# A change to a kernel

A Trainium2 kernel in raw Bass. Each change is traced through the code before it is run; then its result is given, and at the end why.

## The inputs

The reference program's inputs, by name, type and shape:

~~~text
x: float32 [16, 512, 128]
adj: float32 [512, 512]
L0_gnn_Wg0: float32 [128, 128]
L0_gnn_bg0: float32 [128]
L0_gnn_Wg1: float32 [128, 128]
L0_gnn_bg1: float32 [128]
L0_gnn_Wih: float32 [4, 512, 128]
L0_gnn_Whh: float32 [4, 512, 128]
L0_gnn_bih: float32 [4, 512]
L0_gnn_bhh: float32 [4, 512]
L1_gnn_alpha_train: float32 [512]
L1_gnn_w: float32 [128, 128]
L1_gnn_d: float32 [128]
L1_gnn_fc_in_w: float32 [128, 128]
L1_gnn_fc_in_b: float32 [128]
L2_gnn_W1: float32 [128, 128]
L2_gnn_b1: float32 [128]
L2_gnn_W2: float32 [128, 128]
L2_gnn_b2: float32 [128]
L3_gnn_W_lin: float32 [128, 128]
L3_gnn_W_val: float32 [128, 128]
L3_gnn_a: float32 [4, 32]
L3_gnn_W_out: float32 [128, 128]
L3_gnn_src: int32 [256]
L3_gnn_dst: int32 [256]
~~~

## The kernel

This version passes the check below. Parts that the changes do not touch are left out, as marked.

~~~python
from contextlib import ExitStack
import concourse.bass as bass
from concourse import mybir
F32 = mybir.dt.float32
I32 = mybir.dt.int32
ALU = mybir.AluOpType
ACT = mybir.ActivationFunctionType
AX = mybir.AxisListType
ds = bass.ds
P = 128
N = 512
C = N // P
B = 16
D = 128
TINY = 1e-30
HOUSE = N - 2
class Link:
    def __init__(self, eng, sem, lag=0):
        self.eng, self.sem, self.lag, self.n = eng, sem, lag, 0
# ... lines 20 to 24 left out
    def start(self, ins):
        self.n += 1
        ins.then_inc(self.sem, 1)
    def wait(self, back=0):
# ... lines 29 to 40 left out
def take(eng, sem, n=1):
# ... lines 42 to 48 left out
    def sem(name):
        return ctx.enter_context(nc.semaphore(name))
    return sb, ps, sem
def laplacian(nc, k, adj, x):
    with ExitStack() as ctx:
        sb, ps, sem = allocators(nc, ctx)
# ... lines 55 to 67 left out
        pool_link = sem("lap_pool_link")
        block = ctx.enter_context(nc.Block())
        @block.sync
        def _(sp):
            sp.dma_start(k.adj[:], adj.rearrange("(c p) m -> p c m", p=P)).then_inc(adj_loaded, 16)
            for c in range(C):
                sp.dma_start(k.x[:, c], x[:, c * P:(c + 1) * P, :].rearrange("b p d -> p b d")).then_inc(k.x_loaded, 16)
        @block.gpsimd
        def _(pool):
            link = Link(pool, pool_link)
            link(pool.memset(k.ones[:], 1.0))
            pool.affine_select(out=k.ident[:], in_=k.ones[:], compare_op=ALU.is_equal, fill=0.0, base=0,
                               pattern=[[-1, P]], channel_multiplier=1).then_inc(consts, 1)
            pool.iota(k.iota[:], pattern=[[1, N]], base=0, channel_multiplier=0,
                      allow_small_or_imprecise_dtypes=True).then_inc(consts, 1)
            pool.iota(k.node[:], pattern=[[P, C]], base=0, channel_multiplier=1,
                      allow_small_or_imprecise_dtypes=True).then_inc(consts, 1)
        @block.tensor
        def _(pe):
            pe.wait_ge(adj_loaded, 16)
            pe.wait_ge(consts, 3)
            for c in range(C):
                if c >= 2:
                    pe.wait_ge(turn_used, c - 1)
                for r in range(C):
                    last = pe.transpose(turned[:, c % 2, r * P:(r + 1) * P],
                                        k.adj[:, r, c * P:(c + 1) * P], k.ident[:])
                last.then_inc(turn_ready, 1)
            pe.wait_ge(diag_ready, C)
            for c in range(C):
                last = pe.matmul(dinv_row[:, c * P:(c + 1) * P], k.ones[:], dsel[:, c, :], start=True, stop=True)
            last.then_inc(row_ready, 1)
        @block.scalar
        def _(act):
            act.wait_ge(deg_ready, 1)
            act.activation(sums[:, 5, :], sums[:, 4, :], ACT.Sqrt).then_inc(root_ready, 1)
        @block.vector
        def _(dve):
            link = Link(dve, dve_link)
# ... lines 107 to 119 left out
            link(dve.tensor_tensor(deg, deg, diag, ALU.subtract))
            link(dve.tensor_scalar(good, deg, 0.0, None, ALU.is_gt))
            link(dve.tensor_tensor(deg, deg, good, ALU.mult))
            link(dve.tensor_tensor(deg, deg, good, ALU.subtract))
# ... lines 124 to 140 left out
            for c in range(C):
                here = k.neg[:, c, c * P:(c + 1) * P]
                link(dve.scalar_tensor_tensor(out=here, in0=k.ident[:], scalar=tmp[:, c:c + 1], in1=here,
                                              op0=ALU.mult, op1=ALU.add))
NB = 32
DELTA = 2.0 ** -50
def tridiagonal(nc, k):
    with ExitStack() as ctx:
        sb, ps, sem = allocators(nc, ctx)
        BF16 = mybir.dt.bfloat16
        PARTS = 3
# ... lines 152 to 154 left out
        below = sb("below", [P, C, N])
        first = sb("first", [P, C, N])
        vwv = sb("vwv", [P, C, NB + 3, 4])
        x_parts = sb("x_parts", [P, C, PARTS], BF16)
        x_rest = sb("x_rest", [P, C])
# ... lines 160 to 165 left out
        corr_ae = sb("corr_ae", [P, 2, C])
        v_y_ae = sb("v_y_ae", [P, 2, C, PARTS + 1])
        y = sb("y", [P, C])
        inv_mask = sb("inv_mask", [P, C])
        vt_half = sb("vt_half", [P, C])
        v = sb("v", [P, C])
        x_scaled = sb("x_scaled", [P, C])
        y_scaled = sb("y_scaled", [P, C])
        side = sb("side", [P, C])
# ... lines 175 to 177 left out
        tiny = sb("tiny", [P, 1])
        off_panel = sb("off_panel", [P, NB])
# ... lines 180 to 187 left out
        set_up = sem("set_up")
        dve_did = sem("tri_dve_did")
        opened = sem("panel_opened")
        norm_ready = sem("norm_ready2")
        coef_ready = sem("coef_ready")
        row_ready = sem("row_ready2")
        product_ready = sem("product_ready")
        dot_ready = sem("dot_ready")
        root_ready = sem("root_ready2")
        e_ready = sem("e_ready")
        column_ready = sem("column_ready")
        vt_ready = sem("vt_ready")
        half_ready = sem("half_ready")
        turned_ready = sem("turned_ready")
        sides_ready = sem("sides_ready")
        change_ready = sem("change_ready")
# ... lines 204 to 209 stand in the diff
        panels = [(p, p * NB, min(NB, HOUSE - p * NB), p * NB // P) for p in range(N // NB)]
        pos = {}
        def window(c, start, steps):
# ... lines 213 to 228 stand in the diff
            def mark(ins, *name):
                did[0] += 1
                ins.then_inc(dve_did, 1)
                pos[name] = did[0]
            def after(*name):
                dve.wait_ge(dve_did, pos[name])
            def after_all():
                dve.wait_ge(dve_did, did[0])
            dve.wait_ge(set_up, 5)
            mark(dve.memset(vwv[:], 0.0), "clear")
            mark(dve.memset(v_y_ae[:], 0.0), "clear")
            mark(dve.tensor_scalar(A[:], k.neg[:], -1.0, None, ALU.mult), "A")
            after("clear")
            mark(dve.tensor_copy(vwv[:, :, 0, 2], first[:, :, 0]), "e", 0)
            after("A")
            mark(dve.tensor_tensor(y_scaled[:], A[:, :, 0], below[:, :, 0], ALU.mult), "x masked")
            after("x masked")
            mark(dve.scalar_tensor_tensor(out=vwv[:, :, 0, 1], in0=vwv[:, :, 0, 2], scalar=DELTA, in1=y_scaled[:],
                                          op0=ALU.mult, op1=ALU.add), "x", 0)
            mark(dve.scalar_tensor_tensor(out=x_parts[:, :, 0], in0=vwv[:, :, 0, 2], scalar=DELTA, in1=y_scaled[:],
                                          op0=ALU.mult, op1=ALU.add), "x0")
            after("x0")
            mark(dve.tensor_tensor(xx[:], vwv[:, :, 0, 1:3].rearrange("p c t -> p t c"),
                                   vwv[:, :, 0, 1].unsqueeze(1).broadcast_to([P, 2, C]), ALU.mult), "xx")
            mark(dve.tensor_tensor(x_rest[:], vwv[:, :, 0, 1], x_parts[:, :, 0], ALU.subtract), "x_rest")
            mark(dve.tensor_tensor(x_parts[:, :, 1], vwv[:, :, 0, 1], x_parts[:, :, 0], ALU.subtract), "x1")
            after("x1")
            mark(dve.tensor_tensor(x_parts[:, :, 2], x_rest[:], x_parts[:, :, 1], ALU.subtract), "x2", 0)
            mark(dve.tensor_reduce(xx_sum[:], xx[:], AX.X, ALU.add), "xx", 0)
            after_all()
            dve.sem_clear(dve_did)
            did[0] = 0
            dve.nop().then_inc(opened, 1)
            def split(p, c0):
# ... lines 263 to 265 left out
                n_casts = sum(2 * (C - pc0) for pp, _, _, pc0 in panels if pp < p and pc0 < C - 1)
                for i, r in enumerate(range(c0, C)):
                    dve.wait_ge(cast_ready, n_casts + i + 1)
                    mark(dve.tensor_tensor(rest[:, r, o:N], A[:, r, o:N], parts[:, 0, r, o:N], ALU.subtract), "rest", p, r)
                for i, r in enumerate(range(c0, C)):
                    dve.wait_ge(cast_ready, n_casts + (C - c0) + i + 1)
                    mark(dve.tensor_tensor(parts[:, 2, r, o:N], rest[:, r, o:N], parts[:, 1, r, o:N], ALU.subtract),
                         "split", p)
            def step(j, row, c0, last):
                n = C - c0
                here, there = j % 2, 1 - j % 2
                x, e = vwv[:, c0:C, here, 1], vwv[:, c0:C, here, 2]
                x_next, e_next = vwv[:, c0:C, there, 1], vwv[:, c0:C, there, 2]
                s, alpha = norm_of(n)[:, 0:1], norm_of(n)[:, 1:2]
                nb, h = off_panel[:, j:j + 1], tau_panel[:, j:j + 1]
                mask = below[:, c0:C, row + 1]
                corr, ae = corr_ae[:, 0, c0:C], corr_ae[:, 1, c0:C]
                w = vwv[:, c0:C, 2 + j, 1]
                def scaled(out, by):
                    return dve.tensor_tensor(out.rearrange("p c (j t) -> p c j t", t=2), vwv[:, c0:C, 2:2 + j, 0:2],
                                             by.rearrange("p (j t) -> p j t", t=2).unsqueeze(1).broadcast_to([P, n, j, 2]),
# ... lines 287 to 293 left out
                mark(dve.tensor_scalar(sgn, alpha, 0.0, 0.5, ALU.is_ge, ALU.subtract), "sgn")
# ... lines 295 to 297 left out
                after("q")
                mark(dve.scalar_tensor_tensor(out=q2, in0=q, scalar=s, in1=root[:], op0=ALU.mult, op1=ALU.add), "q2")
                if j:
                    after("prod_e")
                else:
                    dve.wait_ge(panel_kept, row // NB)
                mark(dve.tensor_reduce(ae, prod_e[:, c0:C, 0:1 + 2 * j], AX.X, ALU.add), "ae", row)
                after("q2")
                mark(dve.tensor_tensor(nb, q2, sgn, ALU.mult), "nb")
                after("nb")
                mark(dve.scalar_tensor_tensor(out=h, in0=nb, scalar=alpha, in1=s, op0=ALU.mult, op1=ALU.add), "h")
                mark(dve.scalar_tensor_tensor(out=v[:, c0:C], in0=e, scalar=nb, in1=x, op0=ALU.mult, op1=ALU.add), "v")
                dve.wait_ge(e_ready, row + 1)
                mark(dve.reciprocal(inv_nb, nb), "inv_nb")
                after("h")
                mark(dve.reciprocal(tau, h), "tau", row)
                if j:
                    dve.wait_ge(coef_ready, row - row // NB)
                    mark(scaled(prod[:, c0:C, 0:2 * j], coef[:, 0:2 * j]), "prod")
                    after("prod")
                    mark(dve.tensor_reduce(corr, prod[:, c0:C, 0:2 * j], AX.X, ALU.add), "corr")
                else:
                    mark(dve.memset(corr, 0.0), "corr")
                after("corr")
                if n > 1:
                    mark(dve.tensor_tensor(v_y_ae[:, :, c0:C, PARTS], corr_ae[:, :, c0:C],
                                           v[:, c0:C].unsqueeze(1).broadcast_to([P, 2, n]), ALU.mult), "v_corr_ae")
                    dve.wait_ge(product_ready, row + 1)
                    mark(dve.tensor_tensor(v_y_ae[:, 0, c0:C, 0:PARTS], product[:, c0:C, :],
                                           v[:, c0:C].unsqueeze(2).broadcast_to([P, n, PARTS]), ALU.mult), "v_y")
                    mark(dve.tensor_reduce(y[:, c0:C], product[:, c0:C, :], AX.X, ALU.add), "y_base")
                    after("v_y")
                    mark(dve.tensor_reduce(pp_sum[:], v_y_ae[:, :, c0:C, :].rearrange("p t c i -> p t (c i)"), AX.X, ALU.add),
                         "pp", row)
# ... lines 332 to 351 stand in the diff
                after("y_kept")
# ... lines 353 to 358 stand in the diff
                mark(dve.scalar_tensor_tensor(out=k2, in0=nb, scalar=v2, in1=v1, op0=ALU.mult, op1=ALU.add), "k2")
                if n >= 3:
# ... lines 361 to 381 stand in the diff
                                           x_next.unsqueeze(2).unsqueeze(3).broadcast_to([P, n, j + 1, 2]), ALU.mult), "on_pairs")
                    after("on_pairs")
                    mark(dve.tensor_reduce(on_pairs_sum[:, 0:2 * j + 2], on_pairs[:, c0:C, 0:2 * j + 2].rearrange("p c f -> p f c"),
                                           AX.X, ALU.add), "on_pairs", row + 1)
            changed = 0
            for p, base, steps, c0 in panels:
                o = c0 * P
                if p == 0:
                    split(0, 0)
                for j in range(steps):
                    step(j, base + j, c0, j == steps - 1)
# ... lines 393 to 398 stand in the diff
                dve.nop().then_inc(opened, 1)
                for r in range(c0, C):
                    changed += 1
                    dve.wait_ge(change_ready, changed)
                    mark(dve.tensor_tensor(A[:, r, o:N], A[:, r, o:N], change[:, r, o:N], ALU.add), "changed", p + 1, r)
                if p + 1 < len(panels):
                    split(p + 1, panels[p + 1][3])
            after_all()
            for c in range(C):
                mark(dve.tensor_tensor(first[:, c, 0:P], A[:, c, c * P:(c + 1) * P], k.ident[:], ALU.mult), "diag")
            after("diag")
            mark(dve.tensor_scalar(first[:, 0, P:2 * P], k.ident[:], A[:, C - 1, N - 2:N - 1], None, ALU.mult), "last")
            after("last")
            dve.nop().then_inc(set_up, 1)
            dve.wait_ge(set_up, 7)
            dve.wait_ge(panel_kept, len(panels))
# ... lines 415 to 420 stand in the diff
                n = C - c0
                if n >= 3:
                    pe.matmul(norm_of(n), k.ones[:], xx_sum[:], start=True, stop=True).then_inc(norm_ready, 1)
                    return
                for c in range(c0, C):
                    last = pe.matmul(norm_of(n), vwv[:, c, j % 2, 1:2].broadcast_to([P, P]), vwv[:, c, j % 2, 1:3],
                                     start=(c == c0), stop=(c == C - 1))
                last.then_inc(norm_ready, 1)
            def coefs(j, c0):
                if c0 == C - 1:
                    pe.matmul(coef[:, 0:2 * j].rearrange("p (j t) -> p j t", t=2), vwv[:, c0, j % 2, 1:2].broadcast_to([P, P]),
                              vwv[:, c0, 2:2 + j, 1:3], start=True, stop=True).then_inc(coef_ready, 1)
                else:
                    pe.matmul(coef[:, 0:2 * j], k.ones[:], on_pairs_sum[:, 0:2 * j], start=True, stop=True)\
                        .then_inc(coef_ready, 1)
            def row_of(row, j, c0):
                c = (row + 1) // P
                pe.matmul(row_e[:, 0:2 * j].rearrange("p (j t) -> p j t", t=2), vwv[:, c, j % 2, 2:3].broadcast_to([P, P]),
                          vwv[:, c, 2:2 + j, 1:3], start=True, stop=True).then_inc(row_ready, 1)
            def products(c0):
                if c0 == C - 1:
                    last = pe.matmul(product[:, c0, 0:1], A[:, c0, c0 * P:N], vwv[:, c0, x_slot, 1:2],
                                     start=True, stop=True)
                else:
                    for r in range(c0, C):
                        for c in range(c0, C):
                            for i in range(PARTS):
                                last = pe.matmul(product[:, r, 0:PARTS], parts[:, i, c, r * P:(r + 1) * P], x_parts[:, c, :],
# ... lines 449 to 451 left out
            pe.wait_ge(opened, 1)
            for p, base, steps, c0 in panels:
                n = C - c0
                for j in range(steps):
                    row = base + j
# ... lines 457 to 459 left out
                        pe.wait_ge(vt_ready, row)
                    if n <= 2:
                        if j:
                            pe.wait_ge(dve_did, pos["x", row])
                        norm(j, c0)
                    if j:
                        pe.wait_ge(dve_did, pos["w", row - 1])
                        row_of(row, j, c0)
                    if n >= 3:
                        if j:
                            pe.wait_ge(dve_did, pos["xx", row])
                        norm(j, c0)
                        if j:
                            pe.wait_ge(dve_did, pos["on_pairs", row])
# ... lines 474 to 481 stand in the diff
                            pe.wait_ge(dve_did, pos["on_pairs", row])
                        coefs(j, c0)
                    if n > 1:
                        pe.wait_ge(dve_did, pos["pp", row])
                        pe.matmul(totals[:, 0:2], k.ones[:], pp_sum[:], start=True, stop=True).then_inc(dot_ready, 1)
                    else:
                        pe.wait_ge(dve_did, pos["pp", row])
                        pe.matmul(totals[:, 0:2], v[:, c0:C].broadcast_to([P, P]), corr_ae[:, :, c0], start=True, stop=True)\
                            .then_inc(dot_ready, 1)
                o = c0 * P
                pe.wait_ge(vt_ready, base + steps)
                pe.wait_ge(dve_did, pos["w", base + steps - 1])
                for i in range(2):
                    for c in range(c0, C):
                        last = pe.transpose(change[0:4 * steps, i, c * P:(c + 1) * P], window(c, i, steps), k.ident[:])
                last.then_inc(turned_ready, 1)
                pe.wait_ge(sides_ready, 2 * (p + 1))
                for r in range(c0, C):
                    pe.matmul(change[:, r, o:N], vw_t[0:4 * steps, r * P:(r + 1) * P], wv_t[0:4 * steps, o:N],
                              start=True, stop=True).then_inc(change_ready, 1)
                pe.wait_ge(opened, p + 2)
            pe.wait_ge(set_up, 6)
            for c in range(C):
                pe.matmul(change[:, 0, c * P:(c + 1) * P], k.ones[:], first[:, c, 0:P], start=True, stop=True)
            pe.matmul(change[:, 1, 0:P], k.ones[:], first[:, 0, P:2 * P], start=True, stop=True).then_inc(set_up, 1)
        @block.scalar
        def _(act):
            def casts(p, c0, where):
# ... lines 510 to 512 left out
                for r in range(c0, C):
                    if p:
                        act.wait_ge(dve_did, pos["changed", p, r])
                    act.copy(parts[:, 0, r, o:N], A[:, r, o:N]).then_inc(cast_ready, 1)
                for r in range(c0, C):
                    act.wait_ge(dve_did, pos["rest", p, r])
                    act.copy(parts[:, 1, r, o:N], rest[:, r, o:N]).then_inc(cast_ready, 1)
            act.wait_ge(set_up, 5)
            act.wait_ge(opened, 1)
            for p, base, steps, c0 in panels:
                n = C - c0
                casts(p, c0, None)
                for j in range(steps):
                    row = base + j
                    if j == 0:
                        if n == 1:
                            act.wait_ge(dve_did, pos["changed", p, C - 1])
                        act.copy(prod_e[:, c0:C, 0], A[:, c0:C, row + 1]).then_inc(column_ready, 1)
                    act.wait_ge(norm_ready, row + 1)
                    act.activation(root[:], norm_of(n)[:, 0:1], ACT.Sqrt, bias=tiny[:]).then_inc(root_ready, 1)
                    act.copy(vwv[:, c0:C, 1 - j % 2, 2], first[:, c0:C, row + 1]).then_inc(e_ready, 1)
                    act.wait_ge(dve_did, pos["tau", row])
                    act.activation(vwv[:, c0:C, 2 + j, 0:3:2], v[:, c0:C].unsqueeze(2).broadcast_to([P, n, 2]), ACT.Copy,
                                   scale=tau).then_inc(vt_ready, 1)
                    act.wait_ge(vt_ready, row + 1)
                    act.activation(vt_half[:, c0:C], vwv[:, c0:C, 2 + j, 0], ACT.Copy, scale=0.5).then_inc(half_ready, 1)
                    if j + 1 < steps:
                        act.wait_ge(dve_did, pos["ae", row])
                        act.copy(prod_e[:, c0:C, 0], A[:, c0:C, row + 2]).then_inc(column_ready, 1)
                act.wait_ge(turned_ready, p + 1)
                act.copy(wv_t[0:4 * steps, c0 * P:N], change[0:4 * steps, 1, c0 * P:N]).then_inc(sides_ready, 1)
                act.activation(k.off[:, base:base + steps], off_panel[:, 0:steps], ACT.Copy, scale=-1.0)
                act.copy(k.tau[:, base:base + steps], tau_panel[:, 0:steps])
                act.copy(k.refl[:, c0:C, base:base + steps], vwv[:, c0:C, 2:2 + steps, 0])
                act.wait_ge(opened, p + 2)
                act.drain().then_inc(panel_kept, 1)
ROUNDS = 4
CUTS = 15
BLOCK = 8
SPLITS = (N // 32, N // 16, N // 8, N // 4, N // 2)
def eigenvalues(nc, k):
    L = C * CUTS
# ... lines 555 to 557 left out
    with ExitStack() as ctx:
        sb, ps, sem = allocators(nc, ctx)
# ... lines 560 to 564 left out
        steps = sb("steps", [P, CUTS])
# ... lines 566 to 578 left out
        whole = sb("whole", [P, 1])
# ... lines 580 to 597 left out
        set_up = sem("eig_set_up")
        dve_link = sem("eig_dve_link")
        block = ctx.enter_context(nc.Block())
        flat = cut[:].rearrange("p g j -> p (g j)")
        @block.scalar
        def _(act):
            act.nop().then_inc(poly_free, 2)
            with act.Fori(0, (1 + ROUNDS) * H // BLOCK // 2) as _:
                for b in range(2):
                    take(act, poly_full)
                    take(act, sign_free)
                    act.activation(sign[:, b], poly[:, b, :, 1:BLOCK + 2, :], ACT.Sign).then_inc(sign_full, 1)
                    act.drain().then_inc(poly_free, 1)
                    take(act, both_full)
                    take(act, agree_free)
                    act.activation(agree[:], both[:, :, 0:BLOCK * L], ACT.Abs).then_inc(agree_full, 1)
        @block.tensor
        def _(pe):
            pe.nop().then_inc(sign_free, 2)
            pe.nop().then_inc(agree_free, 1)
            pe.wait_ge(set_up, 2)
            def rows_of(b, way, s):
                return sign[:, b, way, s:s + BLOCK, :].rearrange("p s l -> p (s l)")
            def sweep():
                take(pe, total_clear)
                pe.matmul(total[:], identb[:], zero[:], start=True, stop=True, skip_group_check=True)
                with pe.Fori(0, H // BLOCK // 2) as _:
                    for b in range(2):
                        take(pe, sign_full)
                        for way in range(2):
                            here = both[:, way, 0:BLOCK * L]
                            pe.matmul(here, identb[:], rows_of(b, way, 0), start=True, stop=False)
# ... lines 630 to 648 left out
        def _(dve):
            link = Link(dve, dve_link)
            dve.memset(zero[:], 0.0).then_inc(set_up, 1)
            dve.tensor_copy(identb[:], k.ident[:]).then_inc(set_up, 1)
# ... lines 653 to 754 left out
def diffusion_terms(nc, k):
    dt = 1.0 / STEPS
    from math import comb
    with ExitStack() as ctx:
        sb, ps, sem = allocators(nc, ctx)
# ... lines 760 to 766 left out
        S, q, M = k.S, k.M, k.M
# ... lines 768 to 771 left out
        block = ctx.enter_context(nc.Block())
        ready = [0]
        @block.vector
        def _(dve):
# ... lines 776 to 780 left out
            for c in range(C):
                here = slice(c * P, (c + 1) * P)
# ... lines 783 to 810 left out
        def _(act):
            act.activation(half[:], k.alpha[:], ACT.Sigmoid).then_inc(sig, 1)
        @block.tensor
        def _(pe):
            pe.wait_ge(dve_link, ready[1])
            pe.matmul(bank[:, 0, 0:D], k.sq_t[:, 0, :], scaled[:], start=True, stop=True).then_inc(pe_done, 1)
            for j in range(2, STEPS + 1):
                pe.wait_ge(dve_link, ready[j])
                pe.matmul(bank[:, j % 2, 0:D], W[:], power[:, j - 1, :], start=True, stop=True).then_inc(pe_done, 1)
            pe.wait_ge(dve_link, ready[STEPS + 2])
            for i in range(STEPS + 1):
                pe.matmul(bank[:, 2 + i // 4, (i % 4) * D:(i % 4 + 1) * D], k.w[:, 4, :], pi[:, i, :], start=True, stop=True)
                last = pe.matmul(bank[0:1, 5 + i // 4, (i % 4) * D:(i % 4 + 1) * D], k.cols[:, 33:34], pi[:, i, :],
                                 start=True, stop=True)
            last.then_inc(pe_done, 1)
def vectors_and_diffusion(nc, k):
    with ExitStack() as ctx:
        sb, ps, sem = allocators(nc, ctx)
# ... lines 829 to 840 left out
        gam, mask = k.adj, k.u
# ... lines 842 to 851 left out
        block = ctx.enter_context(nc.Block())
        @block.gpsimd
        def _(pool):
            pool.wait_ge(top_ready, 1)
            pool.partition_all_reduce(one[:, 1:2], one[:, 0:1], P, bass.bass_isa.ReduceOp.max).then_inc(tops_ready, 1)
# ... lines 857 to 885 left out
        def _(pe):
            for n, step in enumerate(ORDER):
                kind, i = step[0], step[1]
                here = bank[:, n % 8, :]
                first = max(n - 7, needed(step) + 1)
                if first > 0:
                    pe.wait_ge(free, first)
# ... lines 893 to 908 left out
                elif kind == "bias":
                    for nt in range(C):
                        there = here[:, nt * D:(nt + 1) * D]
# ... lines 912 to 918 left out
                else:
# ... lines 920 to 924 left out
                    if g < 2:
                        pe.wait_ge(free, max(first, place[q, g + 1, 0] + 1))
# ... lines 927 to 940 left out
        def _(act):
            for n, step in enumerate(ORDER):
                kind, i = step[0], step[1]
                here = bank[:, n % 8, :]
# ... lines 945 to 954 left out
                elif kind == "sum":
                    to, here = sums[:, i, :], here[0:1, :]
                elif kind == "bias":
                    to = bias[:, i % 2, :, :].rearrange("p c d -> p (c d)")
                else:
                    q, g, nt = step
                    to, here = held(q, g, nt), here.rearrange("p (b d) -> p b d", d=D)
                act.copy(to, here).then_inc(free, 1)
        @block.vector
        def _(dve):
# ... lines 965 to 1025 left out
            tol, se, ae = one[:, 2:3], one[:, 3:4], one[:, 4:5]
# ... lines 1027 to 1074 left out
def back_transform(nc, k):
    LEVELS = 7
    with ExitStack() as ctx:
        sb, ps, sem = allocators(nc, ctx)
# ... lines 1079 to 1091 left out
        block = ctx.enter_context(nc.Block())
        @block.gpsimd
        def _(pool):
            pool.affine_select(out=upper[:], in_=k.ones[:], compare_op=ALU.is_gt, fill=0.0, base=0,
                               pattern=[[1, P]], channel_multiplier=-1).then_inc(consts, 1)
# ... lines 1097 to 1193 left out
def load(nc, k, ins):
    with ExitStack() as ctx:
        sb, ps, sem = allocators(nc, ctx)
# ... lines 1197 to 1204 left out
        pool_link = sem("load_pool_link")
        vec = sem("vectors_loaded")
        block = ctx.enter_context(nc.Block())
        @block.sync
        def _(sp):
            sp.wait_ge(k.x_loaded, 16 * C)
        @block.scalar
        def _(act):
            def get(to, name, view):
                act.dma_start(to, view(ins[name])).then_inc(loaded, 16)
            get(wih[:], "L0_gnn_Wih", lambda w: w.rearrange("s (g r) d -> r (s g) d", r=P))
            get(whh[:], "L0_gnn_Whh", lambda w: w.rearrange("s (g r) d -> r (s g) d", r=P))
            for i, name in enumerate(("L1_gnn_w", "L3_gnn_W_lin", "L3_gnn_W_val", "L3_gnn_W_out")):
                get(square[:, i, :], name, lambda w: w)
            for i, name in enumerate(("L0_gnn_Wg0", "L0_gnn_Wg1", "L2_gnn_W1", "L2_gnn_W2", "L1_gnn_fc_in_w")):
                get(k.w[:, i, :], name, lambda w: w)
            act.wait_ge(loaded, 16 * 11)
        @block.gpsimd
        def _(pool):
            pool.dma_start(stack[0:16, :], ins["L0_gnn_bih"].rearrange("s (g r) -> (s g) r", r=P)).then_inc(vec, 16)
            pool.dma_start(stack[16:32, :], ins["L0_gnn_bhh"].rearrange("s (g r) -> (s g) r", r=P)).then_inc(vec, 16)
            for i, name in enumerate(("L2_gnn_b1", "L1_gnn_fc_in_b", "L1_gnn_d")):
                pool.dma_start(stack[32 + i:33 + i, :], ins[name].rearrange("(o r) -> o r", o=1)).then_inc(vec, 16)
            pool.dma_start(stack[35:36, :], ins["L3_gnn_a"].rearrange("(o h) j -> o (h j)", o=1)).then_inc(vec, 16)
            for i, name in enumerate(("L0_gnn_bg0", "L0_gnn_bg1", "L2_gnn_b2")):
                pool.dma_start(k.rows[:, i, :], ins[name].rearrange("(o r) -> o r", o=1)).then_inc(vec, 16)
            pool.dma_start(k.alpha[:], ins["L1_gnn_alpha_train"].rearrange("(o n) -> o n", o=1)
                           .broadcast_to([P, N])).then_inc(vec, 16)
            for i, name in enumerate(("L3_gnn_src", "L3_gnn_dst")):
                pool.dma_start(k.edge_row[:, i, :], ins[name].rearrange("(o e) -> o e", o=1)
                               .broadcast_to([P, E])).then_inc(vec, 16)
            pool.wait_ge(vec, 16 * 12)
            pool.nop().then_inc(pool_link, 1)
        @block.tensor
        def _(pe):
            pe.wait_ge(loaded, 16 * 11)
            pe.wait_ge(pool_link, 1)
            for j, src in enumerate((wih, whh)):
                if j:
                    pe.wait_ge(used, 1)
                for s in range(4):
                    for g in range(4):
                        last = pe.transpose(area[:, s, g * P:(g + 1) * P], src[:, s * 4 + g, :], k.ident[:])
                last.then_inc(turned, 1)
            pe.wait_ge(used, 2)
            for i in range(4):
                pe.transpose(area[:, 0, i * P:(i + 1) * P], square[:, i, :], k.ident[:])
            pe.transpose(area[:, 1, 0:36], stack[0:36, :], k.ident[0:36, 0:36]).then_inc(turned, 1)
        @block.vector
        def _(dve):
            for j, to in enumerate((k.wih_t, k.whh_t)):
                dve.wait_ge(turned, j + 1)
                dve.tensor_copy(to[:], area[:].rearrange("p s (g r) -> p (s g) r", r=P)).then_inc(used, 1)
            dve.wait_ge(turned, 3)
            dve.tensor_copy(k.sq_t[:], area[:, 0, :].rearrange("p (i m) -> p i m", m=P)).then_inc(used, 1)
            dve.tensor_copy(k.cols[:], area[:, 1, 0:36]).then_inc(used, 1)
            dve.wait_ge(used, 4)
            dve.tensor_tensor(k.gate_bias[:], k.cols[:, 0:16], k.cols[:, 16:32], ALU.add).then_inc(used, 1)
            dve.wait_ge(used, 5)
def graph_conv(nc, k):
    with ExitStack() as ctx:
        sb, ps, sem = allocators(nc, ctx)
# ... lines 1267 to 1275 left out
        block = ctx.enter_context(nc.Block())
# ... lines 1277 to 1316 left out
        def _(dve):
            dve.wait_ge(ready[3], 1)
            dve.tensor_copy(bias[:], bank[3][:, 0, 0:D]).then_inc(bias_ready, 1)
            dve.tensor_copy(rowsum[:], bank[3][0:1, 1, :])
            dve.drain().then_inc(done[1], 1)
            dve.wait_ge(bias_ready, 1)
            for i in range(B + 2):
                if i < B:
                    dve.wait_ge(ready[0], i + 1)
                    if i >= 2:
                        dve.wait_ge(ready[1], i - 1)
                    dve.tensor_copy(spread[:, i % 2, :], bank[0][:, i % 2, :]).then_inc(done[0], 1)
                b = i - 2
                if 0 <= b:
                    dve.wait_ge(ready[2], b + 1)
                    if b >= 2:
                        dve.wait_ge(ready[3], b)
                    dve.tensor_tensor(mixed[:, b % 2, :, :], bank[2][:, b % 2, :].rearrange("p (c d) -> p c d", d=D),
                                      bias[:].unsqueeze(1).broadcast_to([P, C, D]), ALU.add).then_inc(done[2], 1)
        @block.scalar
        def _(act):
            for i in range(B + 3):
                b = i - 1
                if 0 <= b < B:
                    act.wait_ge(ready[1], b + 1)
                    if b >= 2:
                        act.wait_ge(ready[2], b - 1)
                    act.activation(hidden[:, b % 2, :], bank[1][:, b % 2, :], ACT.Relu).then_inc(done[1], 1)
                b = i - 3
                if 0 <= b < B:
                    act.wait_ge(ready[3], b + 2)
                    act.activation(k.h[:, b, :], bank[3][:, b % 2, :], ACT.Relu).then_inc(done[3], 1)
def lstms(nc, k):
    with ExitStack() as ctx:
        sb, ps, sem = allocators(nc, ctx)
# ... lines 1352 to 1364 left out
        block = ctx.enter_context(nc.Block())
# ... lines 1366 to 1447 left out
        _, ps, sem = allocators(nc, ctx)
# ... lines 1449 to 1451 left out
        block = ctx.enter_context(nc.Block())
        @block.tensor
        def _(pe):
            for b in range(B):
                if b >= 4:
                    pe.wait_ge(used, b - 3)
                for c in range(C):
                    last = pe.transpose(bank[:, b % 4, c * P:(c + 1) * P], k.h[:, b, c * P:(c + 1) * P], k.ident[:])
                last.then_inc(ready, 1)
        @block.vector
        def _(dve):
            for b in range(B):
                dve.wait_ge(ready, b + 1)
                xb = k.x[:, :, b, :]
                dve.tensor_tensor(xb, xb, bank[:, b % 4, :].rearrange("p (c d) -> p c d", d=D), ALU.add)\
                    .then_inc(used, 1)
def layer_norm(nc, k, tag, out=None):
    R = C * B
    with ExitStack() as ctx:
        sb, _, sem = allocators(nc, ctx)
# ... lines 1472 to 1481 left out
        block = ctx.enter_context(nc.Block())
        @block.scalar
        def _(act):
            for c in range(C):
                act.wait_ge(centred, c + 1)
                act.activation(sq[:, c], k.x[:, c], ACT.Square).then_inc(squared, 1)
            act.wait_ge(var_ready, 1)
            act.activation(root[:], var[:], ACT.Sqrt).then_inc(root_ready, 1)
        @block.vector
        def _(dve):
            link = Link(dve, dve_link)
            per = lambda t, c: t[:, c * B:(c + 1) * B]
            for c in range(C):
                link(dve.tensor_reduce(per(mean, c), k.x[:, c], AX.X, ALU.add))
                link(dve.tensor_scalar(per(mean, c), per(mean, c), 1.0 / D, None, ALU.mult))
                dve.tensor_tensor(k.x[:, c], k.x[:, c], per(mean, c).unsqueeze(2).broadcast_to([P, B, D]),
                                  ALU.subtract).then_inc(centred, 1)
            for c in range(C):
                dve.wait_ge(squared, c + 1)
                link(dve.tensor_reduce(per(var, c), sq[:, c], AX.X, ALU.add))
            dve.tensor_scalar(var[:], var[:], 1.0 / D, 1e-5, ALU.mult, ALU.add).then_inc(var_ready, 1)
            dve.wait_ge(root_ready, 1)
            link(dve.reciprocal(root[:], root[:]))
            for c in range(C):
                link(dve.tensor_tensor(k.x[:, c], k.x[:, c], per(root, c).unsqueeze(2).broadcast_to([P, B, D]),
                                       ALU.mult))
        @block.sync
        def _(sp):
            if out is not None:
                for c in range(C):
                    sp.wait_ge(dve_link, 3 * C + 2 + c)
                    sp.dma_start(out[:, c * P:(c + 1) * P, :].rearrange("b p d -> p b d"), k.x[:, c]).then_inc(stored, 16)
                sp.wait_ge(stored, 16 * C)
def turn_x(nc, k):
    with ExitStack() as ctx:
        _, ps, sem = allocators(nc, ctx)
# ... lines 1518 to 1521 left out
        block = ctx.enter_context(nc.Block())
        @block.tensor
        def _(pe):
            for b in range(B):
                if b >= 4:
                    pe.wait_ge((used_dve, used_act)[b % 2], (b - 4) // 2 + 1)
                for c in range(C):
                    last = pe.transpose(bank[:, b % 4, c * P:(c + 1) * P], k.x[:, c, b, :], k.ident[:])
                last.then_inc(ready, 1)
        @block.vector
        def _(dve):
            for b in range(0, B, 2):
                dve.wait_ge(ready, b + 1)
                dve.tensor_copy(k.h[:, b, :], bank[:, b % 4, :]).then_inc(used_dve, 1)
        @block.scalar
        def _(act):
            for b in range(1, B, 2):
                act.wait_ge(ready, b + 1)
                act.copy(k.h[:, b, :], bank[:, b % 4, :]).then_inc(used_act, 1)
def spectral(nc, k):
    with ExitStack() as ctx:
        sb, ps, sem = allocators(nc, ctx)
# ... lines 1544 to 1552 left out
        block = ctx.enter_context(nc.Block())
# ... lines 1554 to 1591 left out
        def _(dve):
# ... lines 1593 to 1595 left out
            for i in range(B + 2):
# ... lines 1597 to 1602 left out
                if 0 <= b:
                    dve.wait_ge(ready[2], b + 1)
                    dve.tensor_tensor(res[:, :, b, :], bank[2][:, b % 2, :].rearrange("p (c d) -> p c d", d=D),
                                      bias[:].unsqueeze(1).broadcast_to([P, C, D]), ALU.add).then_inc(done[2], 1)
# ... lines 1607 to 1613 left out
        def _(act):
            for b in range(B):
                act.wait_ge(ready[1], b + 1)
                if b >= 2:
                    act.wait_ge(ready[2], b - 1)
                act.activation(hid[:, b % 2, :], bank[1][:, b % 2, :], ACT.Relu, bias=k.cols[:, 32:33])\
                    .then_inc(done[1], 1)
E = 256
HEADS = 4
EC = E // P
def attention(nc, k):
    DH = D // HEADS
    with ExitStack() as ctx:
        sb, ps, sem = allocators(nc, ctx)
# ... lines 1628 to 1637 left out
        mask = sb("amask", [P, EC, E])
# ... lines 1639 to 1658 left out
        block = ctx.enter_context(nc.Block())
        @block.gpsimd
        def _(pool):
            pool.memset(a_cols[:], 0.0).then_inc(pool_done, 1)
# ... lines 1663 to 1753 left out
        def _(act):
            act.wait_ge(to_act, 1)
            act.activation(log_row[:], tmp[:, 0, :], ACT.Ln).then_inc(act_done, 1)
            act.wait_ge(to_act, 2)
            act.activation(score[:], top[:], ACT.Exp).then_inc(act_done, 1)
        @block.vector
        def _(dve):
# ... lines 1761 to 1779 left out
            for h in range(HEADS):
                here = slice(h * DH, (h + 1) * DH)
# ... lines 1782 to 1862 left out
        sb, _, sem = allocators(nc, ctx)
# ... lines 1864 to 1886 left out
            k.refl = sb("refl", [P, C, N])
            k.tau = sb("tau", [P, N])
            k.off = sb("off", [P, N])
# ... lines 1890 to 1907 left out
                k.S = sb("S", [P, C, N])
# ... lines 1909 to 1933 left out
~~~

## The check

Each version is built for the chip and then run in the instruction-level simulator with its race detector on. The run must end, and the outputs must be finite and agree with the reference within bounds. A version can fail by a data race, a semaphore race, a deadlock, NaN or inf, wrong values, a read of memory that it has not written, or a refusal by the build. The simulator fills memory that was never written with NaN and refuses most reads of bytes that still belong to an earlier tile.

## Change 1, to the kernel above

~~~diff
--- before.py
+++ after.py
@@ -204,6 +204,9 @@
         cast_ready = sem("cast_ready")
         panel_kept = sem("panel_kept")
         pool_link = sem("tri_pool_link")
+        scaled_ready = sem("x_scaled_ready")
+        side_ready = sem("side_ready")
+        parts_ready = sem("x_parts_ready")
         block = ctx.enter_context(nc.Block())
         q, q2, sgn, inv_nb, tau, k2 = (sc[:, i:i + 1] for i in range(6))
         v1, v2 = totals[:, 0:1], totals[:, 1:2]
@@ -213,16 +216,6 @@
             return vwv[:, c].rearrange("p j t -> p (j t)")[:, 8 + start:8 + start + 4 * steps]
         def norm_of(n):
             return totals[:, 2:4] if n >= 3 else change[:, 0, 0:2]
-        @block.gpsimd
-        def _(pool):
-            link = Link(pool, pool_link)
-            link(pool.memset(below[:], 1.0))
-            link(pool.affine_select(out=first[:], in_=below[:], compare_op=ALU.is_equal, fill=0.0, base=-1,
-                                    pattern=[[P, C], [-1, N]], channel_multiplier=1))
-            pool.affine_select(out=below[:], in_=below[:], compare_op=ALU.is_gt, fill=0.0, base=0,
-                               pattern=[[P, C], [-1, N]], channel_multiplier=1).then_inc(set_up, 1)
-            for t, value in ((k.refl, 0.0), (k.tau, 0.0), (k.off, 0.0), (tiny, TINY * 1e-6)):
-                pool.memset(t[:], value).then_inc(set_up, 1)
         @block.vector
         def _(dve):
             did = [0]
@@ -332,20 +325,16 @@
                 else:
                     dve.wait_ge(product_ready, row + 1)
                     mark(dve.tensor_tensor(corr, product[:, c0, 0:1], corr, ALU.add), "pp", row)
-                mark(dve.tensor_scalar(inv_mask[:, c0:C], mask, inv_nb, None, ALU.mult), "inv_mask")
                 if n > 1:
                     after("y_base")
-                    mark(dve.tensor_tensor(y[:, c0:C], y[:, c0:C], corr, ALU.add), "y")
+                    mark(dve.tensor_tensor(y[:, c0:C], y[:, c0:C], corr, ALU.add), "whole", row)
                     whole = y[:, c0:C]
                 else:
                     whole = corr
-                after("inv_mask")
-                mark(dve.scalar_tensor_tensor(out=x_scaled[:, c0:C], in0=x, scalar=tau, in1=inv_mask[:, c0:C], op0=ALU.mult,
-                                              op1=ALU.mult), "x_scaled")
-                if n > 1:
-                    after("y")
-                mark(dve.tensor_tensor(y_scaled[:, c0:C], whole, inv_mask[:, c0:C], ALU.mult), "y_scaled")
-                mark(dve.scalar_tensor_tensor(out=side[:, c0:C], in0=ae, scalar=nb, in1=whole, op0=ALU.mult, op1=ALU.add), "side")
+                    pos["whole", row] = pos["pp", row]
+                after("whole", row)
+                mark(dve.scalar_tensor_tensor(out=y_scaled[:, c0:C], in0=whole, scalar=inv_nb, in1=mask, op0=ALU.mult,
+                                              op1=ALU.mult), "y_scaled")
                 after("y_scaled")
                 mark(dve.scalar_tensor_tensor(out=y_scaled[:, c0:C], in0=e_next, scalar=-DELTA, in1=y_scaled[:, c0:C],
                                               op0=ALU.mult, op1=ALU.add), "y_kept")
@@ -353,6 +342,7 @@
                 def next_x(out):
                     return dve.scalar_tensor_tensor(out=out, in0=x_scaled[:, c0:C], scalar=v1, in1=y_scaled[:, c0:C],
                                                     op0=ALU.mult, op1=ALU.subtract)
+                dve.wait_ge(scaled_ready, row + 1)
                 dve.wait_ge(dot_ready, row + 1)
                 mark(next_x(x_next), "x", row + 1)
                 dve.wait_ge(half_ready, row + 1)
@@ -361,21 +351,15 @@
                     after("x", row + 1)
                     mark(dve.tensor_tensor(xx[:, :, c0:C], vwv[:, c0:C, there, 1:3].rearrange("p c t -> p t c"),
                                            x_next.unsqueeze(1).broadcast_to([P, 2, n]), ALU.mult), "xx")
+                dve.wait_ge(side_ready, row + 1)
                 after("k2")
                 mark(dve.scalar_tensor_tensor(out=w, in0=vt_half[:, c0:C], scalar=k2, in1=side[:, c0:C], op0=ALU.mult,
                                               op1=ALU.subtract), "w", row)
                 if n > 1:
-                    mark(next_x(x_parts[:, c0:C, 0]), "x0")
+                    mark(next_x(x_parts[:, c0:C, 0]), "x0", row + 1)
                 if n >= 3:
                     after("xx")
                     mark(dve.tensor_reduce(xx_sum[:], xx[:, :, c0:C], AX.X, ALU.add), "xx", row + 1)
-                if n > 1:
-                    after("x0")
-                    mark(dve.tensor_tensor(x_parts[:, c0:C, 1], x_next, x_parts[:, c0:C, 0], ALU.subtract), "x1")
-                    mark(dve.tensor_tensor(x_rest[:, c0:C], x_next, x_parts[:, c0:C, 0], ALU.subtract), "x_rest")
-                    after("x_rest")
-                    mark(dve.tensor_tensor(x_parts[:, c0:C, 2], x_rest[:, c0:C], x_parts[:, c0:C, 1], ALU.subtract),
-                         "x2", row + 1)
                 if n > 1 and not last:
                     mark(dve.tensor_tensor(on_pairs[:, c0:C, 0:2 * j + 2].rearrange("p c (j t) -> p c j t", t=2),
                                            vwv[:, c0:C, 2:3 + j, 1:3],
@@ -393,6 +377,8 @@
                 dve.wait_ge(turned_ready, p + 1)
                 dve.wait_ge(half_ready, base + steps)
                 dve.tensor_copy(vw_t[0:4 * steps, o:N], change[0:4 * steps, 0, o:N]).then_inc(sides_ready, 1)
+                if c0 < C - 1:
+                    dve.wait_ge(parts_ready, base + steps)
                 after_all()
                 dve.sem_clear(dve_did)
                 did[0] = 0
@@ -415,6 +401,37 @@
             mark(dve.tensor_copy(k.diag[:], change[:, 0, :]), "diag")
             mark(dve.tensor_copy(k.off[:, N - 2:N - 1], change[:, 1, P - 1:P]), "off")
             after_all()
+        @block.gpsimd
+        def _(pool):
+            link = Link(pool, pool_link)
+            link(pool.memset(below[:], 1.0))
+            link(pool.affine_select(out=first[:], in_=below[:], compare_op=ALU.is_equal, fill=0.0, base=-1,
+                                    pattern=[[P, C], [-1, N]], channel_multiplier=1))
+            pool.affine_select(out=below[:], in_=below[:], compare_op=ALU.is_gt, fill=0.0, base=0,
+                               pattern=[[P, C], [-1, N]], channel_multiplier=1).then_inc(set_up, 1)
+            for t, value in ((k.refl, 0.0), (k.tau, 0.0), (k.off, 0.0), (tiny, TINY * 1e-6)):
+                pool.memset(t[:], value).then_inc(set_up, 1)
+            pool.wait_ge(opened, 1)
+            for p, base, steps, c0 in panels:
+                n = C - c0
+                for j in range(steps):
+                    row = base + j
+                    here, there = j % 2, 1 - j % 2
+                    x, x_next = vwv[:, c0:C, here, 1], vwv[:, c0:C, there, 1]
+                    nb, whole = off_panel[:, j:j + 1], (y[:, c0:C] if n > 1 else corr_ae[:, 0, c0:C])
+                    pool.wait_ge(dve_did, pos["tau", row])
+                    link(pool.tensor_scalar(x_scaled[:, c0:C], x, tau, inv_nb, ALU.mult, ALU.mult))
+                    pool.tensor_tensor(x_scaled[:, c0:C], x_scaled[:, c0:C], below[:, c0:C, row + 1], ALU.mult)\
+                        .then_inc(scaled_ready, 1)
+                    link(pool.tensor_tensor(side[:, c0:C], corr_ae[:, 1, c0:C], nb.broadcast_to([P, n]), ALU.mult))
+                    pool.wait_ge(dve_did, pos["whole", row])
+                    pool.tensor_tensor(side[:, c0:C], side[:, c0:C], whole, ALU.add).then_inc(side_ready, 1)
+                    if n > 1:
+                        pool.wait_ge(dve_did, pos["x0", row + 1])
+                        link.start(pool.tensor_tensor(x_parts[:, c0:C, 1], x_next, x_parts[:, c0:C, 0], ALU.subtract))
+                        link(pool.tensor_tensor(x_rest[:, c0:C], x_next, x_parts[:, c0:C, 0], ALU.subtract))
+                        pool.tensor_tensor(x_parts[:, c0:C, 2], x_rest[:, c0:C], x_parts[:, c0:C, 1], ALU.subtract)\
+                            .then_inc(parts_ready, 1)
         @block.tensor
         def _(pe):
             def norm(j, c0):
@@ -474,8 +491,8 @@
                             coefs(j, c0)
                     if j == 0:
                         pe.wait_ge(dve_did, pos["split", p] if n > 1 else pos["changed", p, C - 1])
-                    elif n > 1:
-                        pe.wait_ge(dve_did, pos["x2", row])
+                    if n > 1 and row:
+                        pe.wait_ge(parts_ready, row)
                     products(c0)
                     if j and n <= 2:
                         if n == 2:
~~~

### Trace

1. The hunks, in order.
- Three semaphores added: `scaled_ready`, `side_ready`, `parts_ready`.
- The `@block.gpsimd` block is removed from before the vector block (`below`, `first`, `set_up` increments, `tiny`).
- In `step`: `inv_mask`, `x_scaled`, `side` go; the sum into `y` is renamed `"whole", row`; for `n == 1`, `pos["whole", row] = pos["pp", row]`; `y_scaled` becomes one instruction with `inv_nb` and `mask`.
- Before `next_x`: `dve.wait_ge(scaled_ready, row + 1)`.
- Before `w`: `dve.wait_ge(side_ready, row + 1)`; `x0` is keyed by `row + 1`; the `x1`, `x_rest`, `x2` instructions go.
- At panel end: `dve.wait_ge(parts_ready, base + steps)` if `c0 < C - 1`, before `dve.sem_clear(dve_did)`.
- The gpsimd block returns after the vector block, with a loop over all panels and rows that writes `x_scaled`, `side`, `x_parts[..., 1]`, `x_rest`, `x_parts[..., 2]`.
- PE waits on `parts_ready` instead of `pos["x2", row]`.

2. Setup. Does moving the Pool block break its start? It still gives `set_up` one increment from the second `affine_select` and four from the memsets, which meets `dve.wait_ge(set_up, 5)`. Python now runs the vector body first, so `pos["tau", row]`, `pos["whole", row]` and `pos["x0", row + 1]` exist when the Pool body looks them up. The new DVE marks are `"whole", row`, which Pool asks for in every row, and `"x0", row + 1` for `n > 1`, which Pool asks for under `if n > 1`. The names close.

3. Operands. Pool reads only `vwv`, `tau`, `inv_nb`, `below`, `off_panel`, `y`, `corr_ae`, `x_parts`. `tau` and `inv_nb` are columns of `sc`, whose allocation is not printed, but DVE writes both with `reciprocal` and ACT takes `scale=tau`. `nb` and `y` come from `sb`. The Trainium skill's PSUM page bars GpSimd from PSUM; `product`, `totals` and `change` are not touched by the new lines. All printed operands are SBUF.

4. First trips, panel 0, row 0 (`n = 4`, `here = 0`, `there = 1`). Pool passes `opened >= 1`, which DVE gives after its initial clear. It waits for `pos["tau", 0]`. `inv_nb` is marked earlier than `tau`, and `nb` and `ae` earlier still, so one count covers all four reads. `x` in slot 0 was written before the clear. `link(...)` waits between the two instructions on `x_scaled`. `scaled_ready` becomes 1, and DVE waits for 1 before `next_x`. This part closes.

5. `side` at row 0: Pool multiplies `ae` by `nb`, waits for `pos["whole", 0]`, adds `y`, and raises `side_ready` to 1. DVE waits for 1 before `w`. Can DVE overwrite `ae`, `y`, `tau` or `inv_nb` for row 1 while Pool still reads? Those writes come in row 1, after the row-0 waits on `scaled_ready` and `side_ready`. Closed.

6. `x_parts` at row 0: Pool waits for `pos["x0", 1]`, which follows the `x` mark of row 1, and writes parts 1 and 2; `parts_ready` becomes 1. PE at row 1 executes `pe.wait_ge(parts_ready, 1)` before `products`. DVE's next write of `x_parts[..., 0]`, in row 1, comes after `product_ready >= 2`, hence after that PE wait and the products. A middle row, 20, repeats this with counts 20 and 21. `link.start` plus `link` cover part 1 and `x_rest` before part 2, if the unprinted wait inside `link(...)` waits for all started instructions; those lines are left out.

7. Rows with `n == 1` (384 to 509). Pool's last `dve_did` wait of a row is for `pos["whole", row]`, equal to `pos["pp", row]`. It then raises `side_ready`, which DVE waits on before `w`. PE skips `parts_ready` there because of `if n > 1 and row`. Closed within a row.

8. Last trip of panel 0: row 31, `here = 1`, `there = 0`. Pool waits for `pos["x0", 32]`, then raises `parts_ready` to 32. DVE holds its clear behind `dve.wait_ge(parts_ready, base + steps)`, that is 32. So every Pool wait of panel 0 precedes the clear. That direction is closed.

9. What holds Pool's first wait of panel 1 behind the clear? The Pool loop contains `pool.wait_ge(opened, 1)` once, outside `for p, base, steps, c0 in panels:`. After row 31 its next line is `pool.wait_ge(dve_did, pos["tau", 32])`. DVE sets `did[0] = 0` after each clear, so `pos["tau", 32]` counts only from the start of panel 1: the `changed`, `rest` and `split` marks (4 + 4 + 4 = 12), then a few marks of row 32. That is a few tens at most.

10. The value `dve_did` then holds: panel 0 ran 32 steps, each with well over ten marks, so it stands at several hundred. `pos["tau", 32]` is far below it. DVE's clear comes only after the `parts_ready` 32 wait, and that 32nd increment belongs to Pool's last instruction of row 31. Pool's next instruction is the wait, with no wait on `parts_ready`, `opened` or the clear between. Nothing orders the wait of row 32 against `dve.sem_clear(dve_did)`.

11. How do the other readers of `dve_did` cross this boundary? PE ends each panel with `pe.wait_ge(opened, p + 2)`, and ACT with `act.wait_ge(opened, p + 2)`; `opened` is raised by `dve.nop()` after the clear. No `opened` wait of that form is in the Pool loop, so the stale count satisfies Pool. Could `scaled_ready` or `link` hold it? Those are Pool's own semaphores, and they say nothing of DVE's clear.

12. Consequence. Pool, let through by panel-0 increments, computes `x_scaled` for row 32 from the old `tau` and `inv_nb` and raises `scaled_ready` to 33 early. DVE later rewrites `inv_nb` and `tau` in row 32 with nothing ordering those writes after Pool's stale reads, so a data race and wrong values would follow. Is one of them met before the clear? Pool's early write of `x_scaled` follows its `x0` wait, and DVE's last `x_scaled` reads precede that mark; `side` was last read by `w`, also before `x0`. So the row-32 start is ordered in memory, and the semaphore fault comes first: wait and clear are unordered.

13. The same hole exists at every later boundary, including those with `n == 1`, where `side_ready` lets DVE on but nothing stops Pool. The PE wait on `parts_ready` at row 32 can also be met early if Pool runs ahead.

14. Weighing. Inside a panel the new handshakes hold. At the end of panel 0 a Pool wait on `dve_did` can be met by the previous panel's increments and is unordered with the clear; this holds on every schedule, because Pool lacks any wait on `opened` beyond 1. The data race on `tau` and `inv_nb` and the wrong values come after it. The forecast is a semaphore race.

Verdict before the run: it fails with a semaphore race (chance of passing: 3 in 100).

### Result

The version failed with a data race.

~~~text
RaceCondition: Single-core race (core 0)
READ(vwv) without proper synchronization with prior op WRITE(vwv) which is DVE instruction #79, but this READ is only synchronized with DVE instructions through #78.
Prior Instruction I-270 : DVE TensorScalarPtr wait:S[tri_dve_did]>=27 out=[dt.float32@vwv_set+9:[[560, 128], [140, 4]]] in=[dt.float32@vt_half_set:[[4, 128], [1, 4]], dt.float32@sc_set+5:[[8, 128], [1, 1]], dt.float32@side_set:[[4, 128], [1, 4]]] op0=AluOpType.mult reverse0=False op1=AluOpType.subtract reverse1=False apply_transpose=False is_tensor_scalar_addr=False is_scalar_tensor_tensor=True is_tensor_tensor_scan=False negate_second_output=False  update:S[tri_dve_did]++1
Current Instruction I-274 : DVE TensorTensor out=[dt.float32@x_on_pairs_set:[[256, 128], [64, 4], [1, 2]]] in=[dt.float32@vwv_set+9:[[560, 128], [140, 4], [1, 2]], dt.float32@vwv_set+5:[[560, 128], [140, 4], [0, 2]]] op=AluOpType.mult  update:S[tri_dve_did]++1
~~~

## Trying a fix

The prior write I-270, DVE #79, is row 0's `w`: `vwv_set+9` is slot 2, component 1. The current read I-274 is `on_pairs`, reading +9 and, for `x_next`, +5; it is synchronized only through #78. The kernel above marked `w`, then `x0`, and the deleted `after("x0")` and `after("x_rest")` also covered `w`. Now only `after("xx")` remains, and `xx` is marked before `w`. A repair must wait for `w` at the read; `after("w", row)` there serves both `n >= 3` and `n == 2` and leaves Pool's work in place. Separately, steps 9 to 11 hold: Pool can take `pos["tau", 32]` from stale panel-0 counts. Its loop needs `opened >= p + 1` in each panel, as that follows the clear.

~~~diff
--- before.py
+++ after.py
@@ -362,4 +362,5 @@
                     mark(dve.tensor_reduce(xx_sum[:], xx[:, :, c0:C], AX.X, ALU.add), "xx", row + 1)
                 if n > 1 and not last:
+                    after("w", row)
                     mark(dve.tensor_tensor(on_pairs[:, c0:C, 0:2 * j + 2].rearrange("p c (j t) -> p c j t", t=2),
                                            vwv[:, c0:C, 2:3 + j, 1:3],
@@ -412,6 +413,6 @@
             for t, value in ((k.refl, 0.0), (k.tau, 0.0), (k.off, 0.0), (tiny, TINY * 1e-6)):
                 pool.memset(t[:], value).then_inc(set_up, 1)
-            pool.wait_ge(opened, 1)
             for p, base, steps, c0 in panels:
+                pool.wait_ge(opened, p + 1)
                 n = C - c0
                 for j in range(steps):
~~~

The new DVE wait counts `w` before `on_pairs` reads it. `opened` is 1 at the start and `p + 2` after panel p, so Pool enters panel p after its preceding clear. Pool's last `dve_did` waits precede the next clear through `parts_ready`, or `side_ready` when `n == 1`, so no cycle appears. The remaining risk is an ordering supplied by another removed DVE instruction, or a left-out line; the printed operands show none. Chance of passing: 84 in 100.

The patched version passed the check.

The run confirms the two waits together; neither was tested alone, and the patched version was not run on a chip. It cures the reported fault: `on_pairs` now follows the write it reads. The wait on `opened` in each panel cures the hole of steps 9 to 11 by the code. Given up are DVE issuing `on_pairs` before `w` completes and Pool starting a panel before the clear; the move to Pool stays.

## Why change 1 failed

The message applies the rule that a read needs a wait covering the earlier write, or an explicit drain between, even on one engine. Before the change, the waits for `x0` and `x_rest`, both marked after `w`, protected the read. The Trainium skill's VectorE page says the DRAIN does not make a same-engine read-after-write safe, but its measured stale reads vanished with one intervening DVE op. Here `x0` and, for `n >= 3`, the `xx_sum` reduce intervene, so harm on a chip is not settled (not run).

The trace in hindsight. No step visited the waits that left with the `x1`, `x_rest`, `x2` block. Step 1 listed its removal but named only the instructions; later steps assumed that DVE's remaining order held. Comparing the waits left between `w` and `on_pairs` shows, for `n >= 3`, only `after("xx")`, marked before `w`, and for `n == 2` none.

Steps 9 to 11 describe a real second hole. Likely it would be reported next, but no run had the first wait mended and this one left. The patched version does not have it, since `pool.wait_ge(opened, p + 1)` is inside the panel loop and `opened` rises after the clear. Step 14 expected it to be the first report, although `on_pairs` fails already in row 0.

Step 13 is wrong about row 32: PE there waits for `parts_ready >= 32`, which row 31 supplies properly; the early count could matter only from row 33. Step 3's list of what Pool reads leaves out `x_scaled`, `side` and `x_rest`; they too come from `sb`, so its conclusion stands.

To carry over. When instructions leave an engine's program, list each wait deleted with them and check which earlier reads and writes it also covered for the later instructions left behind, here the write `w` for the read by `on_pairs`. A deleted wait needs replacing only where no remaining wait covers the same access.
